# A change to a kernel

A Trainium2 kernel in raw Bass. Each change is traced through the code before it is run; then its result is given, and at the end why.

## The inputs

The reference program's inputs, by name, type and shape:

~~~text
x: float32 [16, 56, 512]
ctx_4096: float32 [16, 1500, 512]
L0_attn_norm_w: float32 [512]
L0_attn_in_proj_w: float32 [18560, 512]
L0_attn_conv_w: float32 [10240, 4]
L0_attn_conv_b: float32 [10240]
L0_attn_dt_bias: float32 [128]
L0_attn_A_log: float32 [128]
L0_attn_Dp: float32 [128]
L0_attn_gnorm_w: float32 [8192]
L0_attn_out_proj_w: float32 [512, 8192]
L0_ffn_W_base: float32 [512, 512]
L0_ffn_b_base: float32 [512]
L0_ffn_W_router: float32 [8, 512]
L0_ffn_lora_A: float32 [8, 16, 512]
L0_ffn_lora_B: float32 [8, 512, 16]
~~~

## The kernel

This version passes the check below. Parts that the changes do not touch are left out, as marked.

~~~python
import concourse.bass as bass
from concourse import mybir
from contextlib import ExitStack
f32 = mybir.dt.float32
f32r = mybir.dt.float32r
ALU = mybir.AluOpType
ACT = mybir.ActivationFunctionType
AX = mybir.AxisListType
P = 128
SEQS, LEN, DM = 16, 56, 512
TOK = SEQS * LEN
PAD = 64
PAIRS = SEQS // 2
HALF = TOK // 2
KT = DM // P
TT = TOK // P
GROUPS, HEADS, HD = 8, 128, 64
# ... lines 18 to 22 left out
KJ, KP = 12, 125
KR, KB = 3, 4
RING = 6
UNIT = KB * DM
SQ, NB = 32, 16
LOWEST = -3.0e38
EXP, RANK = 8, 16
# ... lines 30 to 32 left out
SUB = 32
# ... lines 34 to 38 left out
def layer_kernel(nc, A):
    ctx = ExitStack()
    with ctx:
# ... lines 42 to 45 left out
        def sem(name):
            return ctx.enter_context(nc.semaphore(name))
        acc = sb("acc", [P, TT, DM])
        ident = sb("ident", [P, P])
# ... lines 50 to 67 left out
        hid = sb("hid", [P, 2, SEQS * PAD], f32, mix)
# ... lines 69 to 73 left out
        cs_j = sb("cs_j", [P, PAIRS, HEADS], f32, mix)
        dt_j = sb("dt_j", [P, PAIRS, HEADS], f32, mix)
        conv_w = sb("conv_w", [P, CONVS, TAPS], f32, mix)
        yg = sb("yg", [P, 2, TOK], f32, mix)
        sq = sb("sq", [P, TOK], f32, mix)
        sqsum = sb("sqsum", [P, TOK], f32, mix)
# ... lines 80 to 82 left out
        causal = sb("causal", [P, LEN], f32, mix)
        causal_hi = sb("causal_hi", [P, LEN], f32, mix)
# ... lines 85 to 88 left out
        part = sb("part", [P, TT, DM], f32, mix)
# ... lines 90 to 99 left out
        own = sb("own", [P, SUB], f32, mix)
        picked = sb("picked", [P, TT, SUB], f32, mix)
        ssq = sb("ssq", [P, TT], f32, mix)
        spare = part[:].rearrange("p t d -> p (t d)")
        cs_all, dt_all = spare[:, 0:SEQS * PAD], spare[:, SEQS * PAD:2 * SEQS * PAD]
# ... lines 105 to 109 left out
        qT = sb("qT", [P, KT, 4, P], f32, att)
# ... lines 111 to 114 left out
        x2T = sb("x2T", [P, KT, P], f32, att)
        wbT = sb("wbT", [P, KT, DM], f32, att)
        waT = sb("waT", [P, KT, P + EXP], f32, att)
# ... lines 118 to 122 left out
        widths = dict(
            nmax=1, esum=1, rsum=1, mv2=2, var2=1, rstd2=1, mv3=2, var3=1, rstd3=1,
            lg=8, nlm=1, le=8, lsum=1, lr=1, pr=8, v1=1, k1=8, km1=1, oh1=8, p2=8, v2=1, k2=8, km2=1,
            sel=8, top=8, tsum=1, tr=1, wgt=8, st2=6, st3=6)
# ... lines 127 to 131 left out
        bank = pb("bank", [P, 8, 512])
        proj = [bank[:, 0:2, :], bank[:, 2:4, :]]
        yt = bank[:, 4:6, :]
        ob = bank[:, 6:8, :]
        scores = bank[:, 0:4, 0:KJ * SQ]
        turn = bank[:, 4, :]
        pv = bank[:, 5, :]
        ffn = bank[:, 6, :]
        misc = bank[:, 7, :]
        cs_dram = nc.dram_tensor("cs_scratch", (2, HEADS, PAIRS, LEN), f32).ap()
        names = """params_loaded dtw_loaded consts_set pool_step sqs_done ms0_set r0_set h_scaled
            hT_done h_evac_hi h_evac_lo dtw_hi dtw_lo dt_proj dt_act dt_dve cs_stored cst_done cst_evac
# ... lines 144 to 150 stand in the diff
            hw_done hw_tr hw_evac ffn_done ffn_read var3_done rstd3_done out_ready dstep""".split()
        s = {n: sem(n) for n in names}
        w_loaded = [sem(f"w_loaded{i}") for i in range(3)]
# ... lines 154 to 160 stand in the diff
            if isinstance(g, int):
                if per * g + k > 0:
                    eng.wait_ge(semaphore, per * g + k)
            else:
                eng.wait_ge(semaphore, g * per + k)
        def within(g, c):
            return not isinstance(g, int) or 0 <= g * CT + c < GROUPS * CT
        def has_group(g):
            return not isinstance(g, int) or g < GROUPS
        def w_exists(g, idx):
            return not isinstance(g, int) or g * WT + idx < GROUPS * WT
        def seqs(ap):
            return ap.rearrange("p (b i) -> p b i", b=SEQS)
        def bank_seqs(t):
            return t.rearrange("p h (b i) -> p (h b) i", i=PAD)[:, :, 0:LEN]
        def every_other(ap, b):
            return ap.rearrange("p (q b) i -> p b q i", b=2)[:, b]
        def real(ap):
            return ap.rearrange("p (b i) -> p b i", b=SEQS)[:, :, 0:LEN]
# ... lines 180 to 186 left out
        def x1_pieces(u):
            return sum(1 + ((2 * u + q) * LEN // P != ((2 * u + q + 1) * LEN - 1) // P) for q in range(2))
# ... lines 189 to 194 left out
        def over_groups(eng, body):
            for g in range(GROUPS):
                body(g)
# ... lines 198 to 205 stand in the diff
                             (conv_b[:], A["conv_b"]), (gnorm[:], A["gnorm"]),
                             (skip[0:HD, :], A["skip"][0:1, :].broadcast_to([HD, GROUPS * CT])),
                             (skip[HD:P, :], A["skip"][1:2, :].broadcast_to([HD, GROUPS * CT]))):
                sp.dma_start(dst, src).then_inc(s["params_loaded"], 16)
            def load_w(g, idx):
                if not w_exists(g, idx):
                    return
                wait(sp, s["w_low"], WT, g, idx - 2)
                sp.dma_start(w_raw[:, idx % 3, :], A["w_in"][g * WT + idx, :, :]
                             ).then_inc(w_loaded[idx % 3], 16)
            def load_wo(g, c):
                if not within(g, c):
                    return
                wait(sp, s["wo_low"], CT, g, c - 1)
                if isinstance(g, int) and g == 0 and c == 0:
                    sp.wait_ge(s["dtw_lo"], 1)
                sp.dma_start(wo_raw[:, c % 2, :], A["w_out"][g * CT + c, :, :]).then_inc(wo_loaded[c % 2], 16)
            def load_cs(g, c):
                if not within(g, c):
                    return
                wait(sp, s["m_done"], CT, g, c - 3)
                for half in range(2):
                    src = cs_dram[half, bass.ds(g * 16 + 2 * c, 2), :, :].rearrange("h p i -> (h p i)")
                    sp.dma_start(decay[PAD * half:PAD * half + LEN, c % 4, :],
                                 src.unsqueeze(0).broadcast_to([LEN, TOK])).then_inc(cs_loaded[c % 4], 16)
            for idx in range(2):
                load_w(0, idx)
# ... lines 233 to 239 stand in the diff
                             ).then_inc(s["cs_stored"], 16)
            sp.wait_ge(s["cs_stored"], 32)
            sp.wait_ge(s["zeroed"], 1)
            for c in range(3):
                load_cs(0, c)
            def group(g):
                for st in range(CT):
                    if st == 0 and not (isinstance(g, int) and g == 0):
# ... lines 248 to 253 left out
            over_groups(sp, group)
            rows = A["context"].rearrange("s p n -> (s p) n")
            def load_unit(unit):
                r, slot = unit % KR, slot_of(unit)
                for q in range(2):
                    first = (2 * (unit // KR) + q) * KP
                    spans = ((0, P),) if first + P <= SEQS * KP else ((0, 112), (112, KP))
                    for lo, hi in spans:
                        sp.dma_start(piece(unit)[lo:hi, q, :],
                                     rows[first + lo:first + hi, r * UNIT:(r + 1) * UNIT]
                                     ).then_inc(unit_loaded[slot], 16)
            sp.wait_ge(s["w_used"], GROUPS * WT)
            load_unit(0)
            load_unit(1)
            sp.wait_ge(s["cb_done"], GROUPS)
            load_unit(2)
            sp.wait_ge(s["outb_done"], GROUPS * TT)
            sp.wait_ge(s["sum_done"], GROUPS * TT)
            for unit in range(KR, RING):
                load_unit(unit)
            for dst, src in ((wbT[:], A["w_base"].rearrange("p (k n) -> p k n", k=KT)),
                             (waT[:], A["w_a"].rearrange("p (k n) -> p k n", k=KT)),
                             (wlb[:], A["w_b"]),
                             (bias[:], A["b_base"].broadcast_to([P, DM]))):
                sp.dma_start(dst, src).then_inc(s["ffn_loaded"], 16)
            for u in range(PAIRS):
                if 1 <= u < PAIRS - 1:
                    for r in range(KR):
                        sp.wait_ge(s["v_mm"], KR * (u - 1) + r + 1)
                        load_unit(KR * (u + 1) + r)
        @block.gpsimd
        def _(pool):
# ... lines 286 to 288 left out
            g_.memset(ident[:], 0.0).then_inc(s["pool_step"], 1)
            g_.memset(causal[:], 1.0)
            g_.memset(causal_hi[:], 1.0).then_inc(s["pool_step"], 1)
            pool.wait_ge(s["pool_step"], 2)
            g_.affine_select(out=ident[:], in_=ident[:], compare_op=ALU.not_equal, fill=1.0, base=0,
                             pattern=[[-1, P]], channel_multiplier=1)
            for mask, base in ((causal, 0), (causal_hi, PAD)):
                last = g_.affine_select(out=mask[:], in_=mask[:], compare_op=ALU.is_ge, fill=0.0, base=base,
                                        pattern=[[1, LEN]], channel_multiplier=-1)
            last.then_inc(s["consts_set"], 1)
# ... lines 299 to 302 left out
            g_.memset(cmat[:], 0.0).then_inc(s["zeroed"], 1)
            for i, (lo, hi) in enumerate(((0, 4), (4, TT))):
                pool.wait_ge(s["ms0_set"], i + 1)
                g_.tensor_tensor(r0[:, lo:hi], ms0[:, lo:hi], epsc[:, lo:hi], ALU.pow).then_inc(s["r0_set"], 1)
            def split_low(g, idx):
                if not w_exists(g, idx):
                    return
                wait(pool, s["w_high"], WT, g, idx + 1)
                wait(pool, s["w_used"], WT, g, idx - 2)
# ... lines 312 to 317 stand in the diff
            split_low(0, 0)
            split_low(0, 1)
            pool.wait_ge(s["residual_loaded"], 16)
            g_.tensor_tensor(acc[:], acc[:], acc[:], ALU.add).then_inc(s["residual_set"], 1)
            def y_low(g, c):
# ... lines 323 to 325 left out
                g_.tensor_tensor(y_lo[:, c % 4, :], yg[:, c % 2, :], y_hi[:, c % 4, :].bitcast(f32),
                                 ALU.subtract).then_inc(s["y_low"], 1)
            def add_squares(g, c):
# ... lines 329 to 331 left out
                g_.tensor_tensor(out=sqsum[:], in0=sq[:], in1=sqsum[:], op=ALU.add).then_inc(s["sqsum_done"], 1)
# ... lines 333 to 335 left out
            def group(g, steps=CT):
                for st in range(steps):
# ... lines 338 to 345 left out
                    if st == 1 and not (isinstance(g, int) and g == 0):
# ... lines 347 to 353 left out
            def load_x1(u):
                at_least(pool, s["z2_done"], u - 1)
                at_least(pool, s["q_tr"], u - 1)
                lo, hi = 2 * LEN * u, 2 * LEN * (u + 1)
                pool.wait_ge(s["x1_set"], (hi - 1) // P + 1)
                for q in range(2):
                    at, end = lo + LEN * q, lo + LEN * (q + 1)
                    row = PAD * q
# ... lines 362 to 366 left out
            def store(u):
                pool.wait_ge(s["out_ready"], u + 1)
                for q in range(2):
                    g_.dma_start(A["out"][(2 * u + q) * LEN:(2 * u + q + 1) * LEN, :],
                                 z3[PAD * q:PAD * q + LEN, u % 2, :]).then_inc(stored[u % 2], 16)
            pool.wait_ge(s["x1p_zero"], 1)
            for t in range(TT):
# ... lines 374 to 378 left out
                g_.tensor_tensor(shift1[:, t:t + 1], nmean1[:, t:t + 1], rstd1[:, t:t + 1],
                                 ALU.mult).then_inc(s["ln1_rstd"], 1)
# ... lines 381 to 397 left out
                pool.wait_ge(stored[i], 32 * PAIRS // 2)
        @block.scalar
# ... lines 400 to 406 stand in the diff
            act.wait_ge(s["params_loaded"], 16 * 8)
            act.wait_ge(s["dtw_loaded"], 16)
            a(wo_hi[:, 0, :], wo_raw[:, 0, :], ACT.Copy).then_inc(s["dtw_hi"], 1)
            def split_high(g, idx):
                if not w_exists(g, idx):
                    return
                wait(act, w_loaded[idx % 3], 16 * (WT // 3), g, 16 * (idx // 3 + 1))
                wait(act, s["w_used"], WT, g, idx - 2)
# ... lines 415 to 424 stand in the diff
            a(seqs(yg[:, 0, :]), bank_seqs(proj[1]), ACT.Identity,
              bias=dt_bias[:, 0:1]).then_inc(s["dt_act"], 1)
            act.wait_ge(s["dt_act"], 1)
            a(yg[:, 1, :], yg[:, 0, :], ACT.Abs).then_inc(s["dt_act"], 1)
            act.wait_ge(s["dt_act"], 2)
            a(yg[:, 1, :], yg[:, 1, :], ACT.Exp, scale=-1.0).then_inc(s["dt_act"], 1)
# ... lines 431 to 442 stand in the diff
                a(seqs(conv[:, m % 2, :]), bank_seqs(proj[idx % 2]), ACT.Identity, bias=conv_b[:, bass.ds(col, 1)],
                  scale=conv_w[:, bass.ds(col, 1), TAPS - 1]).then_inc(s["tap0_done"], 1)
            def silu(g, m, dst):
# ... lines 446 to 448 left out
                a(real(dst), seqs(conv[:, m % 2, :]), ACT.Silu).then_inc(s["silu_done"], 1)
            def silu_gate(g, c):
                wait(act, s["w_used"], WT, g, 4 + 2 * c)
                wait(act, s["p_done"], CT, g, c - 1)
                a(seqs(gate[:, c % 2, :]), bank_seqs(proj[1]), ACT.Silu).then_inc(s["gate_done"], 1)
# ... lines 454 to 458 left out
            def y_high(g, c):
# ... lines 460 to 463 left out
                a(y_hi[:, c % 4, :], yg[:, c % 2, :], ACT.Copy).then_inc(s["y_high"], 1)
            def squares(g, c):
                if not within(g, c):
                    return
                if c % CT == 0:
                    wait(act, s["ss_done"], 1, g, 0)
                    a(sqsum[:], yg[:, c % 2, :], ACT.Square).then_inc(s["sq_done"], 1)
                else:
                    wait(act, s["sqsum_done"], 7, g, c - 1 if c > 0 else c)
                    a(sq[:], yg[:, c % 2, :], ACT.Square).then_inc(s["sq_done"], 1)
            def wo_high(g, c):
# ... lines 475 to 478 left out
                a(wo_hi[:, c % 4, :], wo_raw[:, c % 2, :], ACT.Copy,
                  scale=gnorm[:, bass.ds(g * CT + c, 1)]).then_inc(s["wo_high"], 1)
            def distance(g, c):
                if not within(g, c):
                    return
                wait(act, s["d_done"], CT, g, c + 1)
                a(decay[:, c % 4, :], decay[:, c % 4, :], ACT.Abs).then_inc(s["abs_done"], 1)
            def exps(g, lo, hi):
                for c in range(lo, hi):
                    wait(act, s["abs_done"], CT, g, c + 1)
                    a(decay[:, c % 4, :], decay[:, c % 4, :], ACT.Exp, scale=-1.0).then_inc(s["exp_done"], 1)
            def group(g, steps=CT):
# ... lines 491 to 499 stand in the diff
                    if exp_step:
                        exps(g, st, st + 1)
                    if not live and st == 0:
                        wo_high(g, -2)
                        wo_high(g, -1)
                    squares(g, st - 2)
                    if live:
                        if st == 0:
                            first_tap(g, 0, g + GROUPS * CT, 0)
                            wo_high(g, -2)
# ... lines 510 to 514 left out
                            silu(g, 1, cmat[:])
                        else:
                            split_high(g, 4 + 2 * st)
# ... lines 518 to 524 stand in the diff
                        wait(act, s["yres_done"], CT, g, st - 1)
# ... lines 526 to 533 stand in the diff
                            for t in range(TT):
                                wait(act, s["outa_done"], TT, g, t + 1)
                                wait(act, s["sum_done"], TT, g, 0)
                                a(part[:, t, :], ob[:, t % 2, :], ACT.Copy).then_inc(s["outa_evac"], 1)
# ... lines 538 to 543 left out
            def queries(u, blocks):
# ... lines 545 to 550 left out
                src = turn.rearrange("p (k t) -> p k t", k=KT)
                for c in blocks:
                    for row in range(4):
                        last = a(qT[SQ * row:SQ * (row + 1), :, c, :], src[SQ * c:SQ * (c + 1)], ACT.Copy)
                if 3 in blocks:
                    last.then_inc(s["q_set"], 1)
# ... lines 557 to 559 left out
            def x2_evac(u):
                act.wait_ge(s["x2_tr"], u + 1)
                a(x2T[:], misc.rearrange("p (k t) -> p k t", k=KT), ACT.Copy).then_inc(s["x2_evac"], 1)
# ... lines 563 to 568 left out
            def probs_evac(u, r):
                act.wait_ge(s["pT_tr"], KR * u + r + 1)
                at_least(act, s["v_mm"], KR * (u - 1) + r + 1)
                a(probsT[:, KB * r:KB * (r + 1), :], bank[:, r, :].rearrange("p (j t) -> p j t", j=KB),
                  ACT.Copy).then_inc(s["pT_evac12"], 1)
# ... lines 574 to 588 left out
                    queries(u + 1, (2, 3))
            x2_evac(PAIRS - 1)
            router_exp(PAIRS - 1)
# ... lines 592 to 597 stand in the diff
                                ALU.add).then_inc(s["ms0_set"], 1)
                dve.wait_ge(s["r0_set"], i + 1)
# ... lines 600 to 619 stand in the diff
            dve.wait_ge(s["dt_dve"], 2)
            v.scalar_tensor_tensor(out=real(dt_all), in0=seqs(yg[:, 0, :]), scalar=0.0,
                                   in1=seqs(yg[:, 1, :]), op0=ALU.max, op1=ALU.add).then_inc(s["dt_dve"], 1)
# ... lines 623 to 632 stand in the diff
                    if sh == 1:
                        wait(dve, s["tap0_done"], 10, g, m + 1)
                    else:
                        wait(dve, s["conv_tap"], 30, g, 3 * m + sh - 1)
                    v.scalar_tensor_tensor(out=dst[:, :, sh:LEN], in0=src[:, :, 0:LEN - sh],
                                           scalar=conv_w[:, bass.ds(col, 1), TAPS - 1 - sh],
                                           in1=dst[:, :, sh:LEN], op0=ALU.mult,
                                           op1=ALU.add).then_inc(s["conv_tap"], 1)
            def add_skip(g, c):
# ... lines 642 to 646 left out
                for b in range(2):
                    last = v.scalar_tensor_tensor(out=every_other(seqs(yg[:, c % 2, :]), b),
                                                  in0=every_other(real(hid[:, c % 2, :]), b),
                                                  scalar=skip[:, bass.ds(g * CT + c, 1)],
                                                  in1=yt[:, b, :].rearrange("p (q i) -> p q i", i=PAD)[:, :, 0:LEN],
                                                  op0=ALU.mult, op1=ALU.add)
                last.then_inc(s["yres_done"], 1)
            def multiply_gate(g, c):
# ... lines 655 to 658 left out
                v.tensor_tensor(yg[:, c % 2, :], yg[:, c % 2, :], gate[:, c % 2, :],
                                ALU.mult).then_inc(s["p_done"], 1)
            def wo_low(g, c):
                if not within(g, c):
                    return
                wait(dve, s["wo_high"], CT, g, c + 1)
                v.scalar_tensor_tensor(out=wo_lo[:, c % 4, :], in0=wo_raw[:, c % 2, :],
                                       scalar=gnorm[:, bass.ds(g * CT + c, 1)],
                                       in1=wo_hi[:, c % 4, :].bitcast(f32), op0=ALU.mult,
                                       op1=ALU.subtract).then_inc(s["wo_low"], 1)
            def scale_hid(g, c):
                if not within(g, c):
# ... lines 671 to 676 stand in the diff
                        bc(dt_j[:, 4 * r:4 * r + 4, bass.ds(g * 16 + 2 * c, 2)], 3, HD),
                        ALU.mult).then_inc(s["hd_done"], 1)
            def differences(g, c):
                if not within(g, c):
                    return
                wait(dve, cs_loaded[c % 4], 64, g, 32 * (c // 4 + 1))
                t = decay[:, c % 4, :].rearrange("p (h q i) -> p h q i", h=2, i=LEN)
                v.tensor_tensor(t, t, bc(cs_j[:, :, bass.ds(g * 16 + 2 * c, 2)].rearrange("p q h -> p h q"), 3, LEN),
                                ALU.subtract).then_inc(s["d_done"], 1)
            def weigh(g, c):
                if not within(g, c):
                    return
                wait(dve, s["exp_done"], CT, g, c + 1)
                wait(dve, s["y_done"], CT, g, c)
                wait(dve, s["cbm_done"], 1, g, 1 if c >= 0 else 0)
                v.scalar_tensor_tensor(
                    out=mixw[:], in0=decay[:, c % 4, :].rearrange("p (h q i) -> p h q i", h=2, i=LEN), scalar=1.0,
                    in1=bc(cbm[:], 1, 2), op0=ALU.mult, op1=ALU.mult).then_inc(s["m_done"], 1)
            def mask_cb(g):
                wait(dve, s["m_done"], CT, g, 0)
                wait(dve, s["cb_done"], 1, g, 1)
                v.tensor_tensor(cbm[:], ob[:, 0, 0:PAIRS * LEN].rearrange("p (q i) -> p q i", i=LEN),
                                bc(causal[:], 1, PAIRS), ALU.mult).then_inc(s["cbm_done"], 1)
            def group_squares(g):
                wait(dve, s["ss_done"], 1, g, 0)
                v.tensor_tensor(picked[:], ob[:, 0, 0:TT * SUB].rearrange("p (t a) -> p t a", a=SUB),
                                bc(own[:], 1, TT), ALU.mult).then_inc(s["ss_picked"], 1)
                wait(dve, s["ss_picked"], 1, g, 0)
                v.tensor_reduce(ssq[:], picked[:], AX.X, ALU.add).then_inc(s["ss_summed"], 1)
                wait(dve, s["ss_summed"], 1, g, 0)
                v.tensor_scalar(ms[:], ssq[:], 1.0 / (CT * P), RMS_EPS, ALU.mult, ALU.add).then_inc(s["ms_done"], 1)
            def add_output(g, t):
                wait(dve, s["outb_done"], TT, g, t - TT + 1)
                if t == 0:
                    if isinstance(g, int) and g == 1:
# ... lines 712 to 714 left out
                v.tensor_tensor(part[:, t, :], ob[:, (t + 1) % 2, :], part[:, t, :],
                                ALU.add).then_inc(s["psum_added"], 1)
                wait(dve, s["psum_added"], TT, g, t - TT + 1)
                v.scalar_tensor_tensor(out=acc[:, t, :], in0=part[:, t, :], scalar=rg[:, t:t + 1],
                                       in1=acc[:, t, :], op0=ALU.mult, op1=ALU.add).then_inc(s["sum_done"], 1)
            def keys_part(u, r, half):
                wait_unit(dve, KR * u + r)
                at_least(dve, s["s_mm"], 2 * (u - 1) + half + 1)
                for q in range(2):
                    v.transpose(
# ... lines 725 to 734 stand in the diff
                dve.wait_ge(s["ln1_step"], 2 * t + 1)
                v.bn_aggr(mv1[:, t, :], stats[:]).then_inc(s["ln1_step"], 1)
                dve.wait_ge(s["ln1_step"], 2 * t + 2)
                v.tensor_scalar(var1[:, t:t + 1], mv1[:, t, 1:2], LN_EPS, None, ALU.add).then_inc(s["ln1_var"], 1)
                v.tensor_scalar(nmean1[:, t:t + 1], mv1[:, t, 0:1], -1.0, None, ALU.mult).then_inc(s["ln1_var"], 1)
            def group(g, steps=CT):
                live = has_group(g)
                first = isinstance(g, int) and g == 0
                for st in range(steps):
# ... lines 744 to 750 stand in the diff
                        if st == 0:
                            wo_low(g, -2)
                            wo_low(g, -1)
# ... lines 754 to 768 stand in the diff
                        dve.wait_ge(s["p_done"], GROUPS * CT)
                        keys_part(0, 0, 0)
                        keys_part(0, 0, 1)
                    if st == 1 and not first:
                        group_squares(g)
                        for t in range(TT):
# ... lines 775 to 781 stand in the diff
            for r in range(1, KR):
                for half in range(2):
                    keys_part(0, r, half)
            steps = [1]
            def link(ins):
                ins.then_inc(s["dstep"], 1)
                steps[0] += 1
                dve.wait_ge(s["dstep"], steps[0])
            def score_max(u):
                dve.wait_ge(s["s_mm"], 2 * (u + 1))
                at_least(dve, s["exps_done"], u)
                v.tensor_reduce(S["nmax"], scores, AX.XY, ALU.max, negate=True).then_inc(s["nmax_done"], 1)
            def probs_evac(u):
                dve.wait_ge(s["pT_tr"], KR * u + 1)
                at_least(dve, s["v_mm"], KR * (u - 1) + 1)
                v.tensor_copy(probsT[:, 0:KB, :], bank[:, 0, :].rearrange("p (j t) -> p j t", j=KB)
                              ).then_inc(s["pT_evac0"], 1)
            def norm2_sum(u):
# ... lines 800 to 803 left out
                v.scalar_tensor_tensor(out=x2[:, u % 2, :], in0=pv, scalar=S["rsum"], in1=x1p[:, u % 2, :],
                                       op0=ALU.mult, op1=ALU.add).then_inc(s["z2_done"], 1)
            def norm2_stats(u):
# ... lines 807 to 809 left out
                v.tensor_scalar(S["var2"], S["mv2"][:, 1:2], LN_EPS, None, ALU.add).then_inc(s["var2_done"], 1)
            def norm2_apply(u):
                dve.wait_ge(s["rstd2_done"], u + 1)
                v.tensor_scalar(x2[:, u % 2, :], x2[:, u % 2, :], S["mv2"][:, 0:1], S["rstd2"], ALU.subtract,
                                ALU.mult).then_inc(s["x2_done"], 1)
            def route_logits(u):
                dve.wait_ge(s["route_done"], u + 1)
                link(v.tensor_copy(S["lg"], misc[:, P:P + EXP]))
                v.tensor_reduce(S["nlm"], S["lg"], AX.X, ALU.max, negate=True).then_inc(s["lg_done"], 1)
            def route(u):
                dve.wait_ge(s["le_done"], u + 1)
                link(v.reciprocal(S["lr"], S["lsum"]))
                link(v.tensor_scalar(S["pr"], S["le"], S["lr"], None, ALU.mult))
                link(v.tensor_reduce(S["v1"], S["pr"], AX.X, ALU.max))
                link(v.scalar_tensor_tensor(out=S["k1"], in0=S["pr"], scalar=S["v1"], in1=order[:],
                                            op0=ALU.is_equal, op1=ALU.mult))
                link(v.tensor_reduce(S["km1"], S["k1"], AX.X, ALU.max))
                link(v.tensor_scalar(S["oh1"], order[:], S["km1"], None, ALU.is_equal))
                link(v.scalar_tensor_tensor(out=S["p2"], in0=S["oh1"], scalar=-4.0, in1=S["pr"], op0=ALU.mult,
                                            op1=ALU.add))
                link(v.tensor_reduce(S["v2"], S["p2"], AX.X, ALU.max))
# ... lines 831 to 840 left out
                v.tensor_tensor(hw.rearrange("p (e r) -> p e r", r=RANK),
                                misc[:, 0:P].rearrange("p (e r) -> p e r", r=RANK), bc(S["wgt"], 2, RANK),
                                ALU.mult).then_inc(s["hw_done"], 1)
# ... lines 844 to 846 left out
            def norm3_sum(u):
# ... lines 848 to 851 left out
                ins = v.tensor_tensor(z3[:, u % 2, :], ffn, x2[:, u % 2, :], ALU.add)
                ins.then_inc(s["ffn_read"], 1)
                dve.wait_ge(s["ffn_read"], u + 1)
                link(v.tensor_tensor(z3[:, u % 2, :], z3[:, u % 2, :], bias[:], ALU.add))
            def norm3_stats(u):
                link(v.bn_stats(S["st3"], z3[:, u % 2, :]))
                link(v.bn_aggr(S["mv3"], S["st3"]))
                v.tensor_scalar(S["var3"], S["mv3"][:, 1:2], LN_EPS, None, ALU.add).then_inc(s["var3_done"], 1)
            def norm3_apply(u):
                dve.wait_ge(s["rstd3_done"], u + 1)
                v.tensor_scalar(z3[:, u % 2, :], z3[:, u % 2, :], S["mv3"][:, 0:1], S["rstd3"], ALU.subtract,
                                ALU.mult).then_inc(s["out_ready"], 1)
# ... lines 864 to 898 left out
            norm3_apply(PAIRS - 1)
        @block.tensor
# ... lines 901 to 908 stand in the diff
                        pe.wait_ge(s["h_scaled"], t + 1)
                        last = tr([proj[0], proj[1], yt, ob][i // 2][:, i % 2, q * P:(q + 1) * P],
                                  part[:, t, k * P:(k + 1) * P], ident[:])
                    last.then_inc(s["hT_done"], 1)
# ... lines 913 to 919 stand in the diff
                            last = mm(place, w[:, k * P:(k + 1) * P],
                                      x[:, k, half * HALF:(half + 1) * HALF],
                                      start=(k == 0 and i == 0), stop=(k == KT - 1 and i == 2))
# ... lines 923 to 936 stand in the diff
            def transpose_hid(g, c):
                if not within(g, c):
# ... lines 939 to 941 left out
                for r in range(2):
                    for q in range(4):
                        pair = 4 * r + q
                        last = tr(yt[:, r, q * P:(q + 1) * P], hid[:, c % 2, pair * P:(pair + 1) * P], ident[:])
                    last.then_inc(s["t_done"], 1)
            def y_product(g, c):
# ... lines 948 to 951 left out
                for pair in range(PAIRS):
                    for b in range(2):
                        own_rows = slice(PAD * b, PAD * (b + 1))
                        for h in range(2):
                            last = mm(yt[HD * h:HD * (h + 1), b, pair * PAD:pair * PAD + LEN],
                                      hd_dt[own_rows, pair, HD * h:HD * (h + 1)], mixw[own_rows, h, pair, :],
                                      start=True, stop=True)
                last.then_inc(s["y_done"], 1)
# ... lines 960 to 967 stand in the diff
                last.then_inc(s["cb_done"], 1)
            def out_product(t, b, g, done):
                for c in range(4):
                    if t == 0 and c in (0, 3):
                        wait(pe, s["y_low"], CT, g, done - (c == 0))
                        wait(pe, s["wo_low"], CT, g, done - (c == 0))
                    tok = slice(t * P, (t + 1) * P)
                    for i, (y, w) in enumerate(((y_hi, wo_hi), (y_hi, wo_lo), (y_lo, wo_hi))):
                        last = mm(ob[:, b, :], y[:, c, tok], w[:, c, :], start=(c == 0 and i == 0),
                                  stop=(c == 3 and i == 2))
                return last
            def sum_squares(g):
                wait(pe, s["sqsum_done"], 7, g, 0)
                if has_group(g):
                    wait(pe, s["cbm_done"], 1, g, 1)
                for i in range(P // SUB):
                    last = mm(ob[SUB * i:SUB * (i + 1), 0, 0:TT * SUB].rearrange("p (t a) -> p t a", a=SUB),
                              ones[:], sqsum[:].rearrange("p (t i a) -> p i t a", t=TT, a=SUB)[:, i],
                              start=True, stop=True)
                last.then_inc(s["ss_done"], 1)
            def turn_queries(u):
# ... lines 989 to 992 left out
                for k in range(KT):
                    last = tr(turn[:, k * P:(k + 1) * P], x1p[:, u % 2, k * P:(k + 1) * P], ident[:])
                last.then_inc(s["q_tr"], 1)
            def second_half(g):
# ... lines 997 to 999 left out
                for t in range(TT):
                    if t == 1:
                        wait(pe, s["ss_picked"], 1, g, 0)
                    elif t > 1:
# ... lines 1004 to 1009 left out
            def first_half(g):
                wait(pe, s["psum_added"], TT, g, 0)
                wait(pe, s["cbm_done"], 1, g, 1)
# ... lines 1013 to 1016 left out
            def group(g, steps=CT):
                live = has_group(g)
                for st in range(steps):
                    if live and st == 0:
                        wait(pe, s["conv_tap"], 30, g, 0)
                        project(g, 0)
                        wait(pe, s["gate_done"], CT, g, 0)
# ... lines 1024 to 1036 stand in the diff
                        if st:
                            wait(pe, s["gate_done"], CT, g, st)
                        else:
                            wait(pe, s["conv_tap"], 30, g, 6)
# ... lines 1041 to 1046 stand in the diff
                    if live and st == 5:
                        first_half(g)
            over_groups(pe, group)
            group(GROUPS, 2)
            def score(u):
# ... lines 1052 to 1059 left out
                for b in range(NB):
                    if b == 0:
                        pe.wait_ge(s["kT_set"], 12 * u + 10)
                    elif b == NB // 2:
                        pe.wait_ge(s["kT_set"], 12 * u + 12)
                    for row in range(4):
                        lo, n = SQ * row, min(SQ, KP - SQ * row)
                        for q in range(2):
                            last = mm(scores[PAD * q:PAD * (q + 1), row, :].rearrange("p (j i) -> p j i", i=SQ)[:, :, 0:n],
                                      qT[lo:lo + SQ, b // 4, b % 4, PAD * q:PAD * (q + 1)],
                                      keysT[lo:lo + SQ, q, b, :, 0:n], start=(b == 0), stop=(b == NB - 1))
                    if b % 8 == 7:
                        last.then_inc(s["s_mm"], 1)
            def turn_x2(u):
# ... lines 1074 to 1077 left out
                for k in range(KT):
                    last = tr(misc[:, k * P:(k + 1) * P], x2[:, u % 2, k * P:(k + 1) * P], ident[:])
                last.then_inc(s["x2_tr"], 1)
            def feed_forward(u):
# ... lines 1082 to 1084 left out
                for k in range(KT):
                    last = mm(misc[:, 0:P + EXP], x2T[:, k, :], waT[:, k, :], start=(k == 0), stop=(k == KT - 1))
                last.then_inc(s["route_done"], 1)
                at_least(pe, s["ffn_read"], u)
                for k in range(KT):
                    last = mm(ffn, x2T[:, k, :], wbT[:, k, :], start=(k == 0), stop=False)
                last.then_inc(s["base_done"], 1)
            def turn_hw(u):
                pe.wait_ge(s["hw_done"], u + 1)
                tr(misc[:, 0:P], hw, ident[:]).then_inc(s["hw_tr"], 1)
# ... lines 1095 to 1097 left out
            def turn_probs(u, r):
                if r == 0:
                    pe.wait_ge(s["exps_done"], u + 1)
                for j in range(KB):
                    last = tr(bank[:, r, j * P:(j + 1) * P], probs[:, KB * r + j, :], ident[:])
                last.then_inc(s["pT_tr"], 1)
            def values(u, r):
# ... lines 1105 to 1110 left out
                for j in range(KB):
                    for q in range(2):
                        last = mm(pv[PAD * q:PAD * (q + 1), :], probsT[0:KP, KB * r + j, PAD * q:PAD * (q + 1)],
                                  piece(KR * u + r)[0:KP, q, j * DM:(j + 1) * DM],
                                  start=(r + j == 0), stop=(r == KR - 1 and j == KB - 1))
                last.then_inc(s["v_mm"], 1)
# ... lines 1117 to 1137 left out
def layouts(inputs):
# ... lines 1139 to 1144 left out
    gate, hid = tiles[:64], tiles[64:128]
# ... lines 1146 to 1189 left out
~~~

## The check

Each version is built for the chip and then run in the instruction-level simulator with its race detector on. The run must end, and the outputs must be finite and agree with the reference within bounds. A version can fail by a data race, a semaphore race, a deadlock, NaN or inf, wrong values, a read of memory that it has not written, or a refusal by the build. The simulator fills memory that was never written with NaN and refuses most reads of bytes that still belong to an earlier tile.

## Change 1, to the kernel above

~~~diff
--- before.py
+++ after.py
@@ -144,7 +144,7 @@
             w_high w_low w_used tap0_done conv_tap silu_done gate_done t_done hd_done y_done yres_done
             p_done y_high y_low sq_done sqsum_done d_done abs_done exp_done m_done cb_done cbm_done
             ss_done ss_picked ss_summed ms_done rg_done outa_done outa_evac outb_done psum_added sum_done
-            wo_high wo_low zeroed
+            wo_high wo_low zeroed cs_all_set
             residual_loaded residual_set ln1_step ln1_pool ln1_var ln1_rstd x1_set ffn_loaded x1p_zero
             q_tr q_set lowest_set kT_set s_mm v_mm nmax_done exps_done pT_tr pT_evac0 pT_evac12
             base_done z2_done var2_done rstd2_done x2_done x2_tr x2_evac route_done lg_done le_done
@@ -154,7 +154,7 @@
         wo_loaded = [sem(f"wo_loaded{i}") for i in range(2)]
         cs_loaded = [sem(f"cs_loaded{i}") for i in range(4)]
         unit_loaded = [sem(f"unit_loaded{i}") for i in range(RING)]
-        x_loaded = [sem(f"x_loaded{i}") for i in range(2)]
+        x_loaded = [sem(f"x_loaded{i}") for i in range(3)]
         x1_loaded = [sem(f"x1_loaded{i}") for i in range(2)]
         stored = [sem(f"stored{i}") for i in range(2)]
         def wait(eng, semaphore, per, g, k):
@@ -198,8 +198,8 @@
         @block.sync
         def _(sp):
             x = A["x"].rearrange("(t p) d -> p t d", p=P)
-            sp.dma_start(part[:, 0:4, :], x[:, 0:4, :]).then_inc(x_loaded[0], 16)
-            sp.dma_start(part[:, 4:TT, :], x[:, 4:TT, :]).then_inc(x_loaded[1], 16)
+            for i, (lo, hi) in enumerate(((0, 2), (2, 4), (4, TT))):
+                sp.dma_start(part[:, lo:hi, :], x[:, lo:hi, :]).then_inc(x_loaded[i], 16)
             sp.dma_start(wo_raw[:, 0, :], A["w_dt"]).then_inc(s["dtw_loaded"], 16)
             for dst, src in ((norm_w[:], A["norm_w"]), (dt_bias[:], A["dt_bias"]), (a_log[:], A["a_log"]),
                              (conv_w[:], A["conv_w"].rearrange("p (t k) -> p t k", k=TAPS)),
@@ -233,7 +233,7 @@
             sp.dma_start(acc[:], x).then_inc(s["residual_loaded"], 16)
             for idx in range(2, 6):
                 load_w(0, idx)
-            sp.wait_ge(s["dt_dve"], 6)
+            sp.wait_ge(s["cs_all_set"], 1)
             for half in range(2):
                 sp.dma_start(cs_dram[half].rearrange("h p i -> h p i"),
                              cs_all.rearrange("h (p two i) -> h p two i", two=2, i=PAD)[:, :, half, 0:LEN]
@@ -312,6 +312,7 @@
                 slot = idx % 3
                 g_.tensor_tensor(w_lo[:, slot, :], w_raw[:, slot, :], w_hi[:, slot, :].bitcast(f32),
                                  ALU.subtract).then_inc(s["w_low"], 1)
+            pool.wait_ge(s["h_scaled"], TT)
             pool.wait_ge(s["dtw_hi"], 1)
             g_.tensor_tensor(wo_lo[:, 0, :], wo_raw[:, 0, :], wo_hi[:, 0, :].bitcast(f32),
                              ALU.subtract).then_inc(s["dtw_lo"], 1)
@@ -400,7 +401,7 @@
         def _(act):
             a = nc.scalar.activation
             for t in range(TT):
-                act.wait_ge(x_loaded[t // 4], 16)
+                act.wait_ge(x_loaded[min(t // 2, 2)], 16)
                 if t:
                     act.wait_ge(s["sqs_done"], t)
                 a(sq[:, 0:DM], part[:, t, :], ACT.Square, accum_out=ssq0[:, t:t + 1]).then_inc(s["sqs_done"], 1)
@@ -415,10 +416,10 @@
                 a(w_hi[:, idx % 3, :], w_raw[:, idx % 3, :], ACT.Copy).then_inc(s["w_high"], 1)
             split_high(0, 0)
             split_high(0, 1)
-            for k in range(KT):
-                for r, n in ((0, 4), (1, 3)):
+            for r, n in ((0, 4), (1, 3)):
+                for k in range(KT):
                     i = 2 * k + r
-                    act.wait_ge(s["hT_done"], i + 1)
+                    act.wait_ge(s["hT_done"], KT * r + k + 1)
                     a(h_hi[:, k, r * 512:r * 512 + n * P], [proj[0], proj[1], yt, ob][i // 2][:, i % 2, 0:n * P],
                       ACT.Copy, scale=norm_w[:, k:k + 1]).then_inc(s["h_evac_hi"], 1)
             act.wait_ge(s["dt_proj"], 1)
@@ -431,12 +432,11 @@
             a(a_exp[:], a_log[:], ACT.Exp).then_inc(s["dt_act"], 1)
             act.wait_ge(s["dt_act"], 4)
             a(yg[:, 1, :], yg[:, 1, :], ACT.Ln, bias=1.0).then_inc(s["dt_act"], 1)
-            def dt_token_major():
-                for i in range(4):
-                    act.wait_ge(s["cst_done"], i + 1)
-                    dst = (cs_j if i < 2 else dt_j)[:, 4 * (i % 2):4 * (i % 2) + 4, :]
-                    a(dst, [yt, ob][i // 2][:, i % 2, :].rearrange("p (q h) -> p q h", q=4),
-                      ACT.Copy).then_inc(s["cst_evac"], 1)
+            def dt_token_major(i):
+                act.wait_ge(s["cst_done"], i + 1)
+                dst = (cs_j if i < 2 else dt_j)[:, 4 * (i % 2):4 * (i % 2) + 4, :]
+                a(dst, bank[:, (4, 5, 7, 6)[i], :].rearrange("p (q h) -> p q h", q=4),
+                  ACT.Copy).then_inc(s["cst_evac"], 1)
             def first_tap(g, idx, col, m):
                 wait(act, s["w_used"], WT, g, idx + 1)
                 wait(act, s["silu_done"], 10, g, m - 1)
@@ -491,9 +491,12 @@
                 live = has_group(g)
                 first = isinstance(g, int) and g == 0
                 for st in range(steps):
-                    if not (first and st == 0):
+                    if not (first and st < 2):
                         distance(g, st + 2)
-                    exp_step = live and st % 4 == 1
+                    if first and st == 2:
+                        distance(0, 3)
+                        exps(0, 3, 4)
+                    exp_step = live and st % 4 == 1 and not (first and st == 1)
                     if exp_step:
                         exps(g, st - 1, st)
                     y_high(g, st - 2)
@@ -518,7 +521,11 @@
                             wo_high(g, st - 2)
                         first_tap(g, 2 + 2 * st, g * CT + st, 2 + st)
                         if first and st == 0:
-                            dt_token_major()
+                            act.wait_ge(s["dt_dve"], 5)
+                            a(real(cs_all), seqs(sq[:]), ACT.Copy).then_inc(s["cs_all_set"], 1)
+                        if first and st == 1:
+                            dt_token_major(3)
+                            exps(0, 0, 1)
                         if exp_step:
                             exps(g, st + 1, st + 3)
                         split_high(g, 5 + 2 * st)
@@ -526,8 +533,13 @@
                         silu(g, 2 + st, hid[:, st % 2, :])
                         silu_gate(g, st)
                         if first and st == 0:
-                            for c in range(3):
-                                distance(0, c)
+                            for i in range(3):
+                                dt_token_major(i)
+                            distance(0, 0)
+                        if first and st == 1:
+                            distance(0, 1)
+                            distance(0, 2)
+                            exps(0, 1, 3)
                         if st == 5:
                             if first:
                                 act.wait_ge(s["cs_stored"], 32)
@@ -592,6 +604,15 @@
         @block.vector
         def _(dve):
             v = nc.vector
+            v.memset(hid[:].rearrange("p a n -> p (a n)"), 0.0)
+            keep = sqsum[:]
+            v.memset(keep, 1.0).then_inc(s["dt_dve"], 1)
+            dve.wait_ge(s["dt_dve"], 1)
+            v.memset(keep.rearrange("p (b i) -> p b i", i=LEN)[:, :, 0:1], 0.0)
+            dve.wait_ge(s["zeroed"], 1)
+            v.tensor_reduce(own[:], ident[:].rearrange("p (i a) -> p a i", a=SUB), AX.X, ALU.add)
+            v.tensor_copy(causal[PAD:P, :], causal_hi[PAD:P, :]).then_inc(s["dstep"], 1)
+            dve.wait_ge(s["dstep"], 1)
             for i, (lo, hi) in enumerate(((0, 4), (4, TT))):
                 dve.wait_ge(s["sqs_done"], hi)
                 v.tensor_scalar(ms0[:, lo:hi], ssq0[:, lo:hi], 1.0 / DM, RMS_EPS, ALU.mult,
@@ -600,20 +621,15 @@
                 for t in range(lo, hi):
                     v.tensor_scalar(part[:, t, :], part[:, t, :], r0[:, t:t + 1], None,
                                     ALU.mult).then_inc(s["h_scaled"], 1)
-            v.memset(hid[:].rearrange("p a n -> p (a n)"), 0.0)
-            for k in range(KT):
-                for r, n in ((0, 4), (1, 3)):
+            for r, n in ((0, 4), (1, 3)):
+                for k in range(KT):
                     i = 2 * k + r
-                    dve.wait_ge(s["h_evac_hi"], i + 1)
+                    dve.wait_ge(s["h_evac_hi"], KT * r + k + 1)
                     v.scalar_tensor_tensor(out=h_lo[:, k, r * 512:r * 512 + n * P],
                                            in0=[proj[0], proj[1], yt, ob][i // 2][:, i % 2, 0:n * P],
                                            scalar=norm_w[:, k:k + 1],
                                            in1=h_hi[:, k, r * 512:r * 512 + n * P].bitcast(f32),
                                            op0=ALU.mult, op1=ALU.subtract).then_inc(s["h_evac_lo"], 1)
-            keep = sqsum[:]
-            v.memset(keep, 1.0).then_inc(s["dt_dve"], 1)
-            dve.wait_ge(s["dt_dve"], 1)
-            v.memset(keep.rearrange("p (b i) -> p b i", i=LEN)[:, :, 0:1], 0.0)
             dve.wait_ge(s["hT_done"], 8)
             v.memset(spare[:, 0:2 * SEQS * PAD], 0.0).then_inc(s["dt_dve"], 1)
             dve.wait_ge(s["dt_act"], 5)
@@ -623,10 +639,9 @@
             dve.wait_ge(s["dt_dve"], 3)
             v.tensor_scalar(seqs(yg[:, 0, :]), real(dt_all), a_exp[:, 0:1], -1.0, ALU.mult,
                             ALU.mult).then_inc(s["dt_dve"], 1)
-            dve.wait_ge(s["dt_dve"], 4)
-            v.tensor_tensor_scan(sq[:], keep, yg[:, 0, :], 0.0, ALU.mult, ALU.add).then_inc(s["dt_dve"], 1)
-            dve.wait_ge(s["dt_dve"], 5)
-            v.tensor_copy(real(cs_all), seqs(sq[:])).then_inc(s["dt_dve"], 1)
+            def running_sum():
+                dve.wait_ge(s["dt_dve"], 4)
+                v.tensor_tensor_scan(sq[:], keep, yg[:, 0, :], 0.0, ALU.mult, ALU.add).then_inc(s["dt_dve"], 1)
             def taps(g, idx, col, m):
                 dst, src = seqs(conv[:, m % 2, :]), bank_seqs(proj[idx % 2])
                 for sh in range(1, TAPS):
@@ -671,6 +686,8 @@
                     return
                 for r in range(2):
                     wait(dve, s["t_done"], 2 * CT, g, 2 * c + r + 1)
+                    if g + c == 0:
+                        dve.wait_ge(s["cst_evac"], r + 3)
                     v.tensor_tensor(
                         hd_dt[:, 4 * r:4 * r + 4, :].rearrange("p q (h d) -> p q h d", h=2),
                         yt[:, r, :].rearrange("p (q h d) -> p q h d", q=4, h=2),
@@ -725,10 +742,6 @@
                         keysT[:, q, 8 * half:8 * half + 8, KB * r:KB * (r + 1), :].rearrange("p b j i -> p j b i"),
                         piece(KR * u + r)[:, q, :].rearrange("p (j h b i) -> p h j b i", j=KB, h=2, i=SQ)[:, half]
                     ).then_inc(s["kT_set"], 1)
-            dve.wait_ge(s["zeroed"], 1)
-            v.tensor_reduce(own[:], ident[:].rearrange("p (i a) -> p a i", a=SUB), AX.X, ALU.add)
-            v.tensor_copy(causal[PAD:P, :], causal_hi[PAD:P, :]).then_inc(s["dstep"], 1)
-            dve.wait_ge(s["dstep"], 1)
             def norm1_stats(t):
                 dve.wait_ge(s["sum_done"], (GROUPS - 1) * TT + t + 1)
                 v.bn_stats(stats[:], acc[:, t, :]).then_inc(s["ln1_step"], 1)
@@ -744,7 +757,8 @@
                     add_skip(g, st - 2)
                     if live:
                         multiply_gate(g, st - 2)
-                    weigh(g, st - 1)
+                    if not (first and st == 1):
+                        weigh(g, st - 1)
                     if not live:
                         scale_hid(g, st - 1)
                         multiply_gate(g, st - 2)
@@ -754,15 +768,25 @@
                     if live and st == 0:
                         taps(g, 0, g + GROUPS * CT, 0)
                         taps(g, 1, g + GROUPS * CT + GROUPS, 1)
+                        if first:
+                            running_sum()
                     if live:
                         scale_hid(g, st - 1)
                         taps(g, 2 + 2 * st, g * CT + st, 2 + st)
                         wo_low(g, st - 2)
                     if first and st == 0:
-                        dve.wait_ge(s["cst_evac"], 4)
-                        for c in range(3):
-                            differences(0, c)
-                    differences(g, st + 3)
+                        mask_cb(0)
+                        dve.wait_ge(s["cst_evac"], 2)
+                        differences(0, 0)
+                    elif first and st == 1:
+                        weigh(0, 0)
+                        differences(0, 1)
+                        differences(0, 2)
+                    else:
+                        if first and st == 2:
+                            differences(0, 3)
+                            differences(0, 4)
+                        differences(g, st + 3)
                     if not live and st == 1:
                         v.memset(bank[:, 3, 0:KJ * SQ].rearrange("p (j i) -> p j i", i=SQ)[:, :, KP - 3 * SQ:SQ],
                                  LOWEST).then_inc(s["lowest_set"], 1)
@@ -775,7 +799,7 @@
                             add_output(g, t)
                             if not live:
                                 norm1_stats(t)
-                    if live and st == 0:
+                    if live and st == 0 and not first:
                         mask_cb(g)
             over_groups(dve, group)
             group(GROUPS, 2)
@@ -901,8 +925,8 @@
         def _(pe):
             mm, tr = nc.tensor.matmul, nc.tensor.transpose
             pe.wait_ge(s["consts_set"], 1)
-            for k in range(KT):
-                for r, n in ((0, 4), (1, 3)):
+            for r, n in ((0, 4), (1, 3)):
+                for k in range(KT):
                     i = 2 * k + r
                     for q in range(n):
                         t = 4 * r + q
@@ -913,7 +937,7 @@
             def product(out, hi, lo, as_scaled=False):
                 for k in range(KT):
                     if as_scaled:
-                        pe.wait_ge(s["h_evac_lo"], max(2 * k + 2, 4))
+                        pe.wait_ge(s["h_evac_lo"], max(KT + k + 1, KT + 2))
                     for i, (w, x) in enumerate(((hi, h_hi), (hi, h_lo), (lo, h_hi))):
                         for half in range(2):
                             place = out[:, half, :].rearrange("p (b i) -> p b i", i=PAD)[:, :, 0:LEN]
@@ -923,14 +947,15 @@
                 return last
             pe.wait_ge(s["dtw_lo"], 1)
             product(proj[1], wo_hi[:, 0, :], wo_lo[:, 0, :], as_scaled=True).then_inc(s["dt_proj"], 1)
-            def dt_token_major():
-                pe.wait_ge(s["dt_dve"], 6)
-                for i in range(4):
-                    for q in range(4):
-                        pair = 4 * (i % 2) + q
-                        last = tr([yt, ob][i // 2][:, i % 2, q * P:(q + 1) * P],
-                                  (cs_all, dt_all)[i // 2][:, pair * P:(pair + 1) * P], ident[:])
-                    last.then_inc(s["cst_done"], 1)
+            def dt_token_major(i):
+                pe.wait_ge(s["cs_all_set"], 1)
+                if i == 3:
+                    pe.wait_ge(s["cbm_done"], 1)
+                for q in range(4):
+                    pair = 4 * (i % 2) + q
+                    last = tr(bank[:, (4, 5, 7, 6)[i], q * P:(q + 1) * P],
+                              (cs_all, dt_all)[i // 2][:, pair * P:(pair + 1) * P], ident[:])
+                last.then_inc(s["cst_done"], 1)
             def project(g, idx):
                 wait(pe, s["w_low"], WT, g, idx + 1)
                 product(proj[idx % 2], w_hi[:, idx % 3, :], w_lo[:, idx % 3, :]).then_inc(s["w_used"], 1)
@@ -960,8 +985,6 @@
             def cb_product(g):
                 wait(pe, s["silu_done"], 10, g, 2)
                 wait(pe, s["outa_evac"], TT, g, 0)
-                if isinstance(g, int) and g == 0:
-                    pe.wait_ge(s["cst_evac"], 4)
                 for b in range(SEQS):
                     last = mm(ob[PAD * (b % 2):PAD * (b % 2 + 1), 0, b // 2 * LEN:(b // 2 + 1) * LEN],
                               bmat[:, b * PAD:(b + 1) * PAD], cmat[:, b * PAD:b * PAD + LEN], start=True, stop=True)
@@ -1024,13 +1047,14 @@
                         if isinstance(g, int) and g == 0:
                             pe.wait_ge(s["dt_act"], 1)
                         project(g, 1)
-                        if isinstance(g, int) and g == 0:
-                            dt_token_major()
                     if st == 0:
                         transpose_hid(g, -1)
                     if live:
                         wait(pe, s["conv_tap"], 30, g, 3 * st + 6 if st else 3)
                         project(g, 2 + 2 * st)
+                    if g == 0 and st == 1:
+                        dt_token_major(3)
+                        pe.wait_ge(s["cst_evac"], 2)
                     if st:
                         transpose_hid(g, st - 1)
                     if live:
@@ -1041,6 +1065,9 @@
                         project(g, 3 + 2 * st)
                     if live and st == 0:
                         cb_product(g)
+                        if g == 0:
+                            for i in range(3):
+                                dt_token_major(i)
                     y_product(g, st - 1)
                     if st == 1 and not (isinstance(g, int) and g == 0):
                         second_half(g)
~~~

### Trace

1. The diff, hunk by hunk.
 - A new semaphore `cs_all_set`; `x_loaded` grows to three, with loads of `part` tiles 0:2, 2:4 and 4:7, and ACT waits on `min(t // 2, 2)`.
 - SP waits on `cs_all_set` in place of `dt_dve` 6 before storing `cs_all`.
 - Pool gains a wait for `h_scaled` TT.
 - The h transposes and both evacuations become r-outer and k-inner, with counts KT*r+k+1; the dt product's wait changes.
 - `dt_token_major` takes `i` and uses banks (4, 5, 7, 6); the copy into `cs_all` moves to ACT.
 - ACT's `distance`/`exps` order changes in group 0, steps 0 to 2.
 - On DVE, the memsets, `own` and `causal` move to the front, the scan becomes `running_sum`, `scale_hid` gains `cst_evac` waits, and `weigh`, `differences` and `mask_cb` are reordered in group 0.
 - On PE, `cb_product` loses its `cst_evac` wait, the transposes move and `cst_evac` 2 is awaited.

2. `x_loaded`. t = 0,1 wait on 0; t = 2,3 on 1; t = 4,5,6 on 2. Tile 6 gives min(3, 2) = 2, and each semaphore receives 16. DVE reads `part` after `sqs_done`. Covered.

3. Transpose order. The bank stays 2k+r while the count is 4r+k+1 on PE, ACT and DVE alike. Does the dt product overwrite an unread bank? It writes `proj[1]`, banks 2 and 3. Bank 3 is k=1, r=1, the sixth evacuation, and `max(KT + k + 1, KT + 2)` is at least 6. At k=3 it waits for 8, so every bank is drained before `project(0, 0)`. The product at k needs both r pieces of `h_hi[:, k]`, the later being number 4+k+1. That is the wait.

4. Early DVE block. Can `dve.wait_ge(s["zeroed"], 1)` block? The pool increments `zeroed` before its `ms0_set` waits. Lines 299 to 302 are left out, and no printed line makes that part of the pool depend on DVE. `keep` is the first `dt_dve` increment, and the sequence stays 1 (keep), 2 (spare), 3 (`dt_all`), 4 (`yg`), 5 (scan). The pool's `h_scaled` wait needs `r0_set` 2, which the pool issues earlier. No cycle.

5. `cs_all`. ACT waits `dt_dve` 5, so both the scan result in `sq` and the zeroed pads are complete. It copies and increments `cs_all_set`; SP and PE wait on that. `dt_all` (count 3) precedes count 5. DVE reaches `running_sum` after taps 0 and 1, whose first taps ACT issues before this wait. Ordered.

6. Banks in group 0. `cb_product(0)` writes bank 6, whose h data was drained by step 3. i = 0, 1, 2 write banks 4, 5, 7. i = 3 writes bank 6 after `cbm_done` 1, once DVE has read it. `transpose_hid(0, 0)` rewrites banks 4 and 5 after `cst_evac` 2. `scale_hid(0, 0)` reads `dt_j` 0:4 after `cst_evac` 3 and 4:8 after 4. At g=1, c=-1 the test `g + c == 0` also holds, but those counts are long met. No conflict.

7. ACT and DVE at step 0. ACT evacuates i = 0 to 2, then runs `distance(0, 0)`, which needs `d_done` 1. DVE runs taps 0, 1, `running_sum`, taps 2, `mask_cb(0)`, waits `cst_evac` 2, then `differences(0, 0)`. The data come from SP after `cs_all_set`. Both finish: `d_done` = 1, `tap0_done` = 3.

8. Step 1. ACT skips the leading `distance`, runs `first_tap` with m=3 (`tap0_done` 4), `dt_token_major(3)`, `exps(0, 0, 1)`, then later `distance(0, 1)`, `distance(0, 2)` and `exps(0, 1, 3)`. DVE runs `scale_hid(0, 0)`, taps m=3, `weigh(0, 0)` and `differences` for 1 and 2. `d_done` ends at 3. SP's per-step order (lines 248 to 253) is left out; the printed lines show no block here.

9. Step 2 on ACT. The first statement is `if not (first and st < 2): distance(g, st + 2)`. With st=2 this is `distance(0, 4)`, within range, and it executes `wait(act, s["d_done"], CT, g, c + 1)`, that is `d_done` >= 5. The `distance(0, 3)` for step 2 comes after it. Who brings `d_done` from 3 to 5?

10. Only `differences` increments it. Step 1 took the `elif` branch, so `differences(0, 4)` was not issued there as before. At step 2 DVE issues `differences(0, 3)` and `differences(0, 4)` inside the final `else`, after `scale_hid(0, 1)`, `taps(0, 6, 2, 4)` and `wo_low`. The taps begin with `wait(dve, s["tap0_done"], 10, g, m + 1)`, with m=4: `tap0_done` >= 5.

11. Could `tap0_done` reach 5 without ACT passing its wait? The counts are m=0,1,2 at step 0 and m=3 at step 1, so 4. The fifth is `first_tap(g, 2 + 2 * st, g * CT + st, 2 + st)` at ACT's step 2, printed below the leading `distance`. ACT's stream is in order and is held at `d_done` 5. DVE is held at `tap0_done` 5 with `d_done` at 3. Each waits for an instruction behind the other's wait, on every schedule. PE, the pool and SP increment neither semaphore.

12. A second fault lies behind it. ACT would run Abs on slot 0 (c=4), Abs on slot 3 (c=3), then `exps(0, 3, 4)`, waiting `abs_done` >= 4. The Abs for c=4 already supplies the fourth count, so Exp on slot 3 would not be ordered after the Abs on slot 3. That place is never reached.

13. Weighing. The bank moves, the `cs_all` hand-over and the new transpose order hold. The cycle between `d_done` and `tap0_done` in group 0, step 2 is certain and comes before the `abs_done` mix-up. The forecast is a deadlock, with ACT at `distance(0, 4)` and DVE at the taps with m=4.

Verdict before the run: it deadlocks (chance of passing: 3 in 100).

### Result

The version deadlocked.

~~~text
DeadlockException: Deadlock detected!
simulate(): machine quiescent with 20 timeline(s) still parked — deadlock:
  core 0 I-107: parked on SemWait { wait: SyncWait { sync_type: semaphore, id: 120, ant_name: Some("w_low"), wait_mode: sem_ge_imm, wait_value: Some(9), wait_reg: None }, receive_overhead_ns: 0 }
  core 0 I-1714: parked on SemWait { wait: SyncWait { sync_type: semaphore, id: 135, ant_name: Some("d_done"), wait_mode: sem_ge_imm, wait_value: Some(5), wait_reg: None }, receive_overhead_ns: 8 }
  core 0 I-4058: parked on SemWait { wait: SyncWait { sync_type: semaphore, id: 122, ant_name: Some("tap0_done"), wait_mode: sem_ge_imm, wait_value: Some(5), wait_reg: None }, receive_overhead_ns: 7 }
[cut]
~~~

## Trying a fix

Steps 9 to 11 found this cycle: I-1714, parked on `d_done` 5, is ACT's `distance(0, 4)`; I-4058, on `tap0_done` 5, is DVE's taps with m=4. The `w_low` 9 wait is likely a follower. Step 12's Abs order needs mending too.

~~~diff
--- before.py
+++ after.py
@@ -492,9 +492,6 @@
                 first = isinstance(g, int) and g == 0
                 for st in range(steps):
-                    if not (first and st < 2):
+                    if not (first and st < 3):
                         distance(g, st + 2)
-                    if first and st == 2:
-                        distance(0, 3)
-                        exps(0, 3, 4)
                     exp_step = live and st % 4 == 1 and not (first and st == 1)
                     if exp_step:
@@ -541,4 +538,8 @@
                             distance(0, 2)
                             exps(0, 1, 3)
+                        if first and st == 2:
+                            distance(0, 3)
+                            exps(0, 3, 4)
+                            distance(0, 4)
                         if st == 5:
                             if first:
~~~

At step 2 ACT now issues `first_tap` with m=4 before it waits for `d_done` 4 and 5, so DVE can reach both differences. Abs on slot 3 supplies the fourth `abs_done`, and its Exp precedes the Abs for c=4. Step 3 then waits for `d_done` 6, which DVE supplies at the end of step 2. The left-out SP lines and a hidden race are the remaining risks; a pass is likely. Chance of passing: 85 in 100.

The patched version passed the check.

The patched version passed, so the run shows that the cycle is gone. It cures the fault and the step 12 count: Abs for c=3 now supplies the fourth `abs_done`. No run tested that count alone, and the patched version was not run on a chip. Given up is the place of c=3's and c=4's Abs and c=3's Exp at the head of step 2. That `w_low` 9 follows was a guess resting on left-out lines.

## Why change 1 failed

The deciding rule comes from the code: each wait needs an increment that stands behind the other wait on an in-order instruction stream. Before the change, DVE issued `differences(0, 4)` at the end of step 1, ahead of step 2's taps, so ACT's leading wait could be met. A chip would hang too (not run), since both waits are real semaphore waits.

The trace in hindsight. The forecast before the first run, a deadlock, was right. Steps 9 to 11 decided it and hold: three increments of `d_done` and four of `tap0_done` had been issued at the block.

Steps 4 and 8 noted left-out lines (299 to 302 and 248 to 253); the verdict does not rest on them.

Step 12's second fault follows from the code but was never reached in a run. Abs on c=4 would give the fourth `abs_done`, while Abs on c=3, which `exps(0, 3, 4)` needs, would be the fifth. The Trainium skill's VectorE page reports one such stale read on ScalarE: an accumulator output used as the next op's `scale` operand with no semaphore between. That measurement is not of a full tile read back, as here.

To carry over. When a producer's calls are moved to a later step of an unrolled schedule, recount at each consumer wait how many increments were issued before it, and check that the missing ones do not stand behind a wait on something the consumer issues later. Where calls that share one counting semaphore are also reordered, check which call supplies each count.
